# A change to a kernel

A Trainium2 kernel in raw Bass for eight cores. Each change is traced through the code before it is run; then its result is given, and at the end why.

## The inputs

From the reference program:

~~~python
kernel_name = 'mk_vit_tower_cls_d2_tok_img512_r4_559c61'
~~~

The reference program's inputs, by name, type and shape, before any split over the cores:

~~~text
x: float32 [8, 32, 32, 29]
cls_tok: float32 [1, 1, 128]
L0_tok_W: float32 [29, 128]
L0_attn_Wq: float32 [128, 512]
L0_attn_Wk: float32 [128, 512]
L0_attn_Wv: float32 [128, 1024]
L0_attn_Wo: float32 [1024, 128]
L0_attn_bo: float32 [128]
L0_attn_gamma: float32 [128]
L0_attn_beta: float32 [128]
L0_ffn_W_q: float32 [128, 1024]
L0_ffn_keys: float32 [8, 64, 2, 64]
L0_ffn_down_embed: float32 [16384, 128]
L0_ffn_up_embed: float32 [16384, 128]
L1_attn_kernel: float32 [3, 128, 128]
L1_ffn_r_w1: float32 [128, 32]
L1_ffn_r_b1: float32 [32]
L1_ffn_r_w2: float32 [32, 3]
L1_ffn_r_b2: float32 [3]
L1_ffn_wq0: float32 [128, 128]
L1_ffn_wk0: float32 [128, 128]
L1_ffn_wv0: float32 [128, 128]
L1_ffn_wo0: float32 [128, 128]
L1_ffn_wq1: float32 [128, 128]
L1_ffn_wk1: float32 [128, 64]
L1_ffn_wv1: float32 [128, 64]
L1_ffn_wo1: float32 [128, 128]
L1_ffn_wq2: float32 [128, 128]
L1_ffn_wk2: float32 [128, 16]
L1_ffn_wv2: float32 [128, 16]
L1_ffn_wo2: float32 [128, 128]
~~~

## The kernel

This version passes the check below. Parts that the changes do not touch are left out, as marked.

~~~python
import math
from contextlib import ExitStack
import numpy as np
import concourse.bass as bass
from concourse import mybir
FP32 = mybir.dt.float32
I32 = mybir.dt.int32
FR = mybir.dt.float32r
ALU = mybir.AluOpType
ACT = mybir.ActivationFunctionType
AX = mybir.AxisListType.X
CORES = 8
IMAGES = 2
SEQ = 1025
F = 29
D = 128
H0, K0 = 8, 64
NE_HEADS, NKEYS, DKEY, TOPK = 8, 64, 64, 16
H1, K1 = 8, 16
KV_OPTS = (8, 4, 1)
RH = D // 4
T = 114
NT = 9
SP = T * NT
CH = 342
NC = SP // CH
LAST = SEQ - (NT - 1) * T
BANK = 512
RUN = [TOPK // (i + 1) for i in range(TOPK)]
START = [sum(RUN[:i]) for i in range(TOPK)]
NCAND = sum(RUN)
SINGLES = next(i for i in range(TOPK) if RUN[i] == 1)
REMOVED = -3.0e38
UNITS = H0 * NT
# ... lines 35 to 76 left out
def post_steps(slot, place):
    found = []
    for g in range(GROUPS - 1):
        k = 3 * (slot - post_slot(g)) + place
# ... lines 81 to 85 left out
def look_steps(slot):
    return [(lt, step) for lt in range(LOOKS_IN) for step in range(len(LOOK_AT)) if tile_slot(lt) + LOOK_AT[step] == slot]
def pool_steps(slot):
    return [(lt, step) for step in (3, 2, 0, 1) for lt in range(LOOKS_IN) if tile_slot(lt) + POOL_AT[step] == slot]
def look_exps(slot):
    return [lt for lt in range(LOOKS_IN) if slot == tile_slot(lt) + 9]
def lookahead_jobs():
    jobs = [(-1, 0, "k", 0, c) for c in range(NC)] + [(-1, 0, "q", 0, 0)] + [(-1, 0, "m", 0, c) for c in range(4)]
    for s in range(STREAM + LAST_SLOTS):
        if s % 3 == 0 and 0 <= s // 3 - 3 < ALL_CHUNKS:
            jobs.append((s, 0, "o", 0, s // 3 - 3))
        for p, slots in enumerate(OWN_KEYS):
            if s in slots[:NC]:
                jobs.append((s, 0, "k", p + 1, slots.index(s)))
# ... lines 100 to 103 left out
        if s % 6 in (2, 4, 5) and 0 <= (s - PEER_KEYS) // 6 < 4:
            jobs.append((s, 0, "k", 4 + (s - PEER_KEYS) // 6, (2, 4, 5).index(s % 6)))
# ... lines 106 to 110 left out
        if s in SETUP_SLOTS:
            jobs.append((s, 2, "w", 0, SETUP_SLOTS.index(s)))
# ... lines 113 to 117 left out
            if s == look_slot(g) + 1 and g < GROUPS_IN:
                jobs.append((s, 2, "d", 0, g))
        for kind, slots in (("e", OWN_WEIGHTS_T), ("u", OWN_EXPERTS), ("y", OWN_TOKENS)):
            if s in slots:
                jobs.append((s, 2, kind, 0, slots.index(s)))
        jobs += [(s, 2, "s", 0, 2 * lt + side) for lt in range(LOOKS_IN + 1) for side in range(2)
                 if s == tile_slot(lt) + 3 * side]
# ... lines 125 to 158 stand in the diff
    return job[2] in "kq"
def pairs_before(i):
    return sum(is_pair(job) for job in JOBS[:i])
def projections_before(i):
    return sum(job[2] in "kqv" for job in JOBS[:i])
def job_of(kind, n, c):
    return next(i for i in range(len(JOBS)) if JOBS[i][2:] == (kind, n, c))
def moves_of(i):
    return 4 if JOBS[i][2] == "k" else 8
def moved_through(i):
    n = pairs_before(i)
    return 16 * sum(moves_of(k) for k in range(i + 1) if is_pair(JOBS[k]) and (n - pairs_before(k)) % STAGED == 0)
def job_bank(i):
    return i if i < FIRST_JOBS else 7
def vit_kernel(nc, x, cls_tok, W, Wq, Wk, Wv, Wo, bo, gamma, beta, W_q, keys, down, up, qkv,
               r_w1, r_b1, r_w2, r_b2, wq, wk, wv, wo, pe, out):
    ctx = ExitStack()
    with ctx:
        def sb(name, shape, dt=FP32):
            return ctx.enter_context(nc.sbuf_tensor(name, shape, dt))
        def signal(name):
            return ctx.enter_context(nc.semaphore(name))
        ps = ctx.enter_context(nc.psum_tensor("ps", [128, 8 * BANK], FP32))
        def banks(first, n, p, w):
            return ps[0:p, first * BANK:(first + n) * BANK].rearrange("p (n w) -> p n w", n=n)[:, :, 0:w]
        ident = sb("ident", [128, 128])
        sum_row = sb("sum_row", [128, 128])
        marks = sb("marks", [128, 3, 2, K1])
# ... lines 187 to 216 left out
        chosen = sb("chosen", [128, 3 * D + 2 * H1 * 4 * K1])
        w_sel = chosen[:, 0:3 * D]
        w_thrice = chosen[:, 3 * D:].rearrange("p (n h r c) -> p n h r c", n=2, h=H1, r=4)
        xnT_look = chosen[:, 0:SP]
        look_qT = chosen[:, 0:NE_HEADS * 2 * DKEY]
        wo_sel = sb("wo_sel", [128, 2, D])
# ... lines 223 to 226 left out
        xnT = sb("xnT", [D, SP])
# ... lines 228 to 247 left out
        stage = sb("stage", [128, 2048])
# ... lines 249 to 273 left out
        o2T = big[:, o:o + 2 * SP].rearrange("p (g s) -> p g s", g=2)
        o += 2 * SP
        p2 = big[0:T, o:o + 8 * CH].rearrange("p (r j q) -> p r j q", r=4, j=2)
        o = max(o + 8 * CH, 2 * SP + NT * D + 4 * SP)
        q4, o = place("q4", o, [128, 4, SP], FR)
        head_rows = (slice(0, 64), slice(64, T))
        k4, o = place("k4", o, [128, 4, SP], FR)
# ... lines 281 to 284 left out
        v2, o = place("v2", o, [T, NT, H1, 32])
        top = sb("top", [T, 2, 2, NE_HEADS, TOPK])
        sims = sb("sims", [T, 2, NE_HEADS * NKEYS])
        cand = stage[0:T, 0:2 * NE_HEADS * NCAND].rearrange("p (r h c) -> p r h c", r=2, h=NE_HEADS)
        left = stage[0:T, 2 * NE_HEADS * NCAND:4 * NE_HEADS * NCAND].rearrange("p (r h c) -> p r h c", r=2, h=NE_HEADS)
# ... lines 290 to 294 left out
        wexpT = stage[0:NCAND, 0:SP]
        value_sb = stage[0:T, 4 * NE_HEADS * NCAND:4 * NE_HEADS * NCAND + 3 * D].rearrange("p (j d) -> p j d", j=3)
# ... lines 297 to 374 left out
        mean_ready = signal("mean_ready")
        r1_ps = signal("r1_ps")
        r1_ready = signal("r1_ready")
        r2_ps = signal("r2_ps")
        route_in = signal("route_in")
        route_exp = signal("route_exp")
# ... lines 381 to 388 stand in the diff
        build_read = signal("build_read")
# ... lines 390 to 395 stand in the diff
        xsum_ready = signal("xsum_ready")
        ksum_ps = signal("ksum_ps")
        s3_ps = signal("s3_ps")
        p3_ready = signal("p3_ready")
        pv3_quad = signal("pv3_quad")
        pads_zero = signal("pads_zero")
        o3_sb = signal("o3_sb")
# ... lines 403 to 413 left out
        def _(sp):
# ... lines 415 to 417 left out
            def load_image(b):
# ... lines 419 to 422 left out
                sp.dma_start(xin[0:LAST, NT - 1, :], xb[T * (NT - 1) - 1:SEQ - 1, :]).then_inc(x_loaded, 16)
# ... lines 424 to 440 left out
            load_late(stage[0:NKEYS, 0:1024].rearrange("k (h c) -> k h c", h=NE_HEADS),
                 keys.rearrange("h k s d -> k h (s d)"))
            for dst, src in ((stage[:, 1024:1152], down), (w_up, up)):
# ... lines 444 to 458 left out
            def move_keys(i, pair, c):
                if pair >= 4:
                    sp.wait_ge(score_ps, 2 * PHASE + 6 * (pair - 4) + 6)
                for j, rows in enumerate((low, high)):
                    to = (2 * pair % H0 + j, slice(CH * c, CH * (c + 1)))
                    move(i, k_all[low, to[0], to[1]], pair_high, rows)
                    move(i, k_all[high, to[0], to[1]], pair_rest, rows)
            def move_queries(i, pair):
                if pair >= 2:
                    sp.wait_ge(score_ps, 6 * (pair - 1))
                for j, rows in enumerate((low, high)):
                    for half in (low, high):
                        move(i, q_high[half, 2 * (pair % 2) + j, :], pair_high, rows)
                        move(i, q_rest[half, 2 * (pair % 2) + j, :], pair_rest, rows)
            for i, (_, _, kind, pair, c) in enumerate(JOBS):
# ... lines 474 to 479 left out
            def load_routes():
                sp.wait_ge(routes_free, 1)
                for i, nkv in enumerate(KV_OPTS):
                    sp.dma_start(w_all[:, i, 0:D], wq[i]).then_inc(routes_loaded, 16)
                    for hh in range(H1):
                        kv = hh * nkv // H1
                        for first, w in ((D, wk), (2 * D, wv)):
                            sp.dma_start(w_all[:, i, first + K1 * hh:first + K1 * (hh + 1)],
                                         w[i][:, kv * K1:(kv + 1) * K1]).then_inc(routes_loaded, 16)
                        sp.dma_start(wo_all[32 * (hh % 4):32 * (hh % 4) + K1, i, hh // 4, :],
                                     wo[i][hh * K1:(hh + 1) * K1, :]).then_inc(routes_loaded, 16)
            def finish():
                for c in range(NC):
                    first, end = 3 * c, min(3 * c + 3, NT - 1)
                    sp.wait_ge(ring_read, through_ring("out", c, 0))
                    sp.dma_start(out[T * first:T * end, :].rearrange("(t p) d -> p t d", p=T),
                                 y[:, first:end, :]).then_inc(stored, 16)
                sp.dma_start(out[T * (NT - 1):SEQ, :], y[0:LAST, NT - 1, :]).then_inc(stored, 16)
# ... lines 498 to 500 left out
        ROUTE_LOADS = 16 * len(KV_OPTS) * (1 + 3 * H1)
        @block.gpsimd
        def _(pool):
# ... lines 504 to 508 left out
            nc.gpsimd.memset(mring[:, :, SEQ:SP], 0.0).then_inc(pool_setup, 1)
# ... lines 510 to 512 left out
            nc.gpsimd.affine_select(out=sum_row[:].rearrange("p (j c) -> p j c", c=32),
                                    in_=sum_row[:].rearrange("p (j c) -> p j c", c=32),
                                    compare_op=ALU.not_equal, fill=1.0, base=-K1,
                                    pattern=[[-32, 4], [0, 32]], channel_multiplier=1)
            for n, (first, width) in enumerate(((2 * K1, K1), (K1, K1), (3 * K1, 2))):
                nc.gpsimd.affine_select(out=marks[:, n, :, 0:width], in_=marks[:, n, :, 0:width],
# ... lines 519 to 558 left out
            def add_values(cc):
                image, c, _ = block_of(cc)
# ... lines 561 to 576 left out
            def lookup_after():
                for t in range(LOOKS_IN, TILES + 2):
# ... lines 579 to 586 left out
                    if t == LOOKS_IN + 3:
                        link(nc.gpsimd.memset(v2[:], 0.0))
                        nc.gpsimd.memset(v2[:, :, :, K1:K1 + 1], 1.0).then_inc(pads_zero, 1)
            stream()
            pool.wait_ge(pv_done, ALL_CHUNKS)
            nc.gpsimd.memset(p1ring[:, :, SEQ:SP], 0.0).then_inc(p1_pads, 1)
# ... lines 593 to 601 left out
        def _(act):
            def copy(dst, src):
                return nc.scalar.activation(dst, src, ACT.Copy)
            def normed_T(k, dst, first):
                act.wait_ge(xnT_ps[k], 1)
                copy(dst[:].rearrange("p (c w) -> p c w", c=NC), banks(first, 3, D, CH)).then_inc(xnT_ready[k], 1)
            def summed_T(k, n):
# ... lines 609 to 614 left out
                copy(xnT[:, SEQ:SP], ps[:, (NC - 1) * BANK + SEQ - last_:(NC - 1) * BANK + CH]).then_inc(xnT_ready[k], 1)
            def patches(n):
                act.wait_ge(xT_ps, n)
                copy(xinT.rearrange("p (c w) -> p c w", c=NC), banks(0, 3, F, CH)).then_inc(xT_ready, 1)
            def sims_out(n):
# ... lines 620 to 622 left out
                copy(sims[:, n % 2, :], ps[0:T, 7 * BANK:8 * BANK]).then_inc(sim_sb, 1)
# ... lines 624 to 631 left out
            def look_tokens(g):
                act.wait_ge(tokens_ps, NC + g + 1)
                c = g % NC
                copy(xnT_look[:, CH * c:CH * (c + 1)], ps[:, 7 * BANK:7 * BANK + CH]).then_inc(tokens_sb, 1)
# ... lines 636 to 638 left out
            def weights_T(n):
                act.wait_ge(wexpT_ps, n)
                copy(wexpT.rearrange("p (c w) -> p c w", c=NC), banks(3, 3, NCAND, CH)).then_inc(wexpT_sb, 1)
            def stream():
                def values_out(cc):
                    at = 3 * cc % UNITS
# ... lines 645 to 652 left out
                def high_part(i):
                    _, _, kind, n, c = JOBS[i]
# ... lines 655 to 658 left out
                    if kind == "m":
                        act.wait_ge(fuse_ps, c + 1)
                        dst = (w_vT[:], w_vo[:])[c // 2][:, 4 * (c % 2):4 * (c % 2) + 4, :]
                        bank = ps[:, job_bank(i) * BANK:(job_bank(i) + 1) * BANK]
                        copy(dst.rearrange("p h n -> p (h n)"), bank).then_inc(fuse_sb, 1)
# ... lines 664 to 666 left out
                    if kind == "t":
                        act.wait_ge(tokens_ps, c + 1)
                        copy(xnT_peer[:, CH * c:CH * (c + 1)], ps[:, 7 * BANK:7 * BANK + CH]).then_inc(tokens_sb, 1)
# ... lines 670 to 674 left out
                    if kind == "e":
                        act.wait_ge(own_wexpT_ps, c + 1)
                        copy(xnT[0:NCAND, CH * c:CH * (c + 1)],
# ... lines 678 to 681 left out
                    if kind == "y":
                        act.wait_ge(xnT_ps[2], c + 1)
                        copy(xnT[:, CH * c:CH * (c + 1)], ps[:, 7 * BANK:7 * BANK + CH]).then_inc(xnT_ready[2], 1)
                        return
                    if kind == "w":
# ... lines 687 to 690 left out
                        copy(dst, ps[:, 7 * BANK:7 * BANK + dst.shape[1]]).then_inc(setup_sb, 1)
                        return
                    act.wait_ge(job_ps, projections_before(i) + 1)
                    bank = ps[:, job_bank(i) * BANK:(job_bank(i) + 1) * BANK]
                    if kind == "v":
                        if n >= H0:
                            act.wait_ge(pv_done, 2 * H0 + n - H0 + 1)
                        copy(v_all[:, n % H0, 3 * c:3 * c + 3, :].rearrange("p t d -> p (t d)"),
                             bank[0:T, 0:3 * D]).then_inc(high_done, 1)
                    else:
                        staged = pairs_before(i)
                        if staged >= STAGED:
                            earlier = next(k for k in range(i) if is_pair(JOBS[k]) and pairs_before(k) == staged - STAGED)
                            act.wait_ge(moved[staged % STAGED], moved_through(earlier))
                        copy(pair_high[:, staged % STAGED, :], bank[:, 0:CH]).then_inc(high_done, 1)
                for i in jobs_at(-1, 0):
                    high_part(i)
                for s in range(STREAM + LAST_SLOTS):
                    if s < STREAM:
# ... lines 710 to 712 left out
                        copy(ring[:, s % 2, :].rearrange("p (c w) -> p c w", c=NC),
                             banks(0, 3, T, CH)).then_inc(score_sb, 1)
# ... lines 715 to 717 left out
                    if 0 <= u < STREAM:
                        act.wait_ge(masked, u + 1)
                        nc.scalar.activation(mring[:, u % 3, 0:SEQ], mring[:, u % 3, 0:SEQ], ACT.Exp,
# ... lines 721 to 723 left out
                    if (s - 8) % 3 == 0 and 0 <= c < ALL_CHUNKS:
# ... lines 725 to 727 left out
                        copy(oT[:, c % 2, :], ps[:, 6 * BANK:6 * BANK + CH]).then_inc(oT_ready, 1)
# ... lines 729 to 731 left out
                    if 0 <= u < STREAM:
# ... lines 733 to 737 left out
                        copy(dst[:, :, :, T * j:T * (j + 1)],
                             banks(3, 3, T, CH).rearrange("p i (k q) -> p i k q", k=3)).then_inc(probT_sb, 1)
# ... lines 740 to 745 left out
            def second_projections():
                act.wait_ge(q1_ps, 1)
                nc.scalar.activation(q1T.rearrange("p (c w) -> p c w", c=NC), banks(0, 3, D, CH),
                                     ACT.Copy, scale=0.125).then_inc(q1_act, 1)
                act.wait_ge(q1_ps, 2)
                copy(k1T.rearrange("p (c w) -> p c w", c=NC), banks(3, 3, D, CH)).then_inc(k1_ready, 1)
                act.wait_ge(q1_ps, 3)
                copy(v1.rearrange("p (c j) d -> p c (j d)", c=NC), banks(0, 3, T, 3 * D)).then_inc(q1_act, 1)
            def look_and_attend():
                left = TILES - LOOKS_IN
                for s in range(NT + 1):
                    u = s - 1
                    if 0 <= u:
# ... lines 759 to 761 left out
                        copy(pt1[:, u % 2, :, :].rearrange("p (i k) q -> p i (k q)", i=NC),
                             banks(3, 3, T, CH)).then_inc(p1T_sb, 1)
                    if s < NT:
# ... lines 765 to 767 left out
                        nc.scalar.activation(p1ring[:, s % 2, 0:SEQ], ps[0:T, 0:SEQ], ACT.Exp,
# ... lines 769 to 780 left out
            def routed_setup():
# ... lines 782 to 785 left out
                for i, (kind, g, c) in enumerate(BUILDS):
# ... lines 787 to 789 left out
                    dst = qk_high[:, "qk".index(kind), CH * c:CH * (c + 1)]
                    src = ps[:, i % BUILD_BANKS * BANK:i % BUILD_BANKS * BANK + CH]
                    if kind == "q":
                        copy(dst, src).then_inc(build_high, 1)
                    else:
                        nc.scalar.activation(dst, src, ACT.Identity, bias=mark[:, 2:3],
                                             scale=1.0).then_inc(build_high, 1)
# ... lines 797 to 803 stand in the diff
                        kk = LAST if m % NT == NT - 1 else T
                        for n in (2 * m, 2 * m + 1):
# ... lines 806 to 812 stand in the diff
            def load(dst, src):
                NLOAD[0] += 16
                act.dma_start(dst, src).then_inc(loaded, 16)
            load(w_vo[:], Wv.rearrange("m (h d) -> m h d", h=H0))
            load(bo_t[:], bass.AP(bo.tensor, 0, [[0, T], [1, D]]))
            load(w_o0[:], Wo.rearrange("(h d) n -> d h n", h=H0))
            patches(1)
            patches(2)
            normed_T(0, xnT, 3)
# ... lines 822 to 827 left out
            copy(w_qT, ps[:, 7 * BANK:7 * BANK + D]).then_inc(q1_act, 1)
# ... lines 829 to 833 left out
        def _(dve):
            dve.wait_ge(pool_setup, 2)
            nc.vector.tensor_copy(rank[:], rank_i[:])
            nc.vector.reduce_max(mark[:], marks[:].rearrange("p n j c -> p n (j c)"),
                                 axis=AX).then_inc(dve_setup, 1)
# ... lines 839 to 887 left out
            def row_max(first, dst):
                return nc.vector.tensor_reduce(dst, ps[0:T, first:first + SEQ], axis=AX, op=ALU.max, negate=True)
            def beside_stream(s):
# ... lines 891 to 895 left out
                elif 0 <= s - RSTD_SLOT < RSTD_STEPS:
                    link(rstd_step(s - RSTD_SLOT, LN_EPS))
                elif 0 <= s - NORM_SLOT < NT:
# ... lines 899 to 902 left out
                elif s == TOKENS_SLOT + 5:
# ... lines 904 to 922 left out
            def own_step(s, place):
                if s == OWN_WEIGHTS and place == 0:
                    expert_weights(1)
                elif s in OWN_ADDS and place == 0:
                    c = OWN_ADDS.index(s)
# ... lines 928 to 931 left out
                elif s - 1 in OWN_ADDS and place == 1:
                    c = OWN_ADDS.index(s - 1)
# ... lines 934 to 984 left out
            def stream():
# ... lines 986 to 995 left out
                for s in range(STREAM + LAST_SLOTS):
                    early = s // 3 - 2
                    if s % 3 == 0 and SCALED <= early < ALL_CHUNKS:
                        at = 3 * early % UNITS
                        dve.wait_ge(prob_ready, 3 * early + 3)
                        nc.vector.reciprocal(rrec[:, at:at + 3], rowsum[:, at:at + 3]).then_inc(over_sums_ready, 1)
# ... lines 1002 to 1011 left out
                    if s % 3 == 0 and 0 <= cc < SCALED:
                        at = 3 * cc % UNITS
# ... lines 1014 to 1053 left out
            def best_of_tile(t):
                after = [0, 0]
                for half in range(3):
                    for side in range(2):
# ... lines 1058 to 1062 left out
                        else:
                            dve.wait_ge(dve_seq, after[side])
# ... lines 1065 to 1096 left out
            def over_heads(n):
                dve.wait_ge(wnorm_ready, n + 1)
                nc.vector.reduce_sum(wexp[:, n // NT, n % NT, :], prob_of(n).rearrange("p h c -> p c h"),
                                     axis=AX).then_inc(heads_added, 1)
# ... lines 1101 to 1163 left out
            def add_attended():
# ... lines 1165 to 1175 left out
                link(nc.vector.tensor_scalar(rs[0:LAST, NT - 1:NT], ps[0:LAST, 7 * BANK + NT - 1:7 * BANK + NT],
                                             -1.0, None, ALU.mult))
                nc.vector.reduce_max(small[0:T, 2:3], rs, axis=AX).then_inc(rs_part, 1)
                dve.wait_ge(rs_all, 1)
                link(nc.vector.scalar_tensor_tensor(eq, rs, small[0:T, 4:5], rank[:], ALU.is_equal, ALU.mult))
                nc.vector.reduce_max(small[0:T, 3:4], eq, axis=AX).then_inc(rs_part, 1)
# ... lines 1182 to 1188 left out
            def routed_setup():
                dve.wait_ge(xnT_ready[4], 2)
                nc.vector.tensor_scalar(small[:, 9:10], token_sums[:, 1, 0:1], token_sums[:, 1, 1:2], 1.0 / SEQ,
# ... lines 1192 to 1198 left out
                link(nc.vector.reduce_max(small[0:1, 12:13], lg, axis=AX))
# ... lines 1200 to 1203 left out
                link(nc.vector.reduce_max(small[0:1, 12:13], lg, axis=AX))
# ... lines 1205 to 1219 left out
                choose(w_sel, [w_all[:, i, :] for i in range(3)])
                for n, scale in enumerate((1.0 / math.sqrt(K1), 1.0)):
                    src = w_sel[:, D * n:D * (n + 1)].rearrange("p (h a c) -> p h a c", h=H1, a=1)
                    last = nc.vector.tensor_scalar(w_thrice[:, n, :, 0:3, :], src.broadcast_to([D, H1, 3, K1]),
                                                   scale, None, ALU.mult)
                last.then_inc(wsel_ready, 1)
                for i, (kind, g, c) in enumerate(BUILDS):
                    dve.wait_ge(build_high, i + 1)
                    part = slice(CH * c, CH * (c + 1))
                    sign = q_sign if kind == "q" else k_sign
                    nc.vector.scalar_tensor_tensor(
# ... lines 1231 to 1250 stand in the diff
                p, c = stage // NC, stage % NC
                tiles = slice(6 * c, 6 * c + 6)
                def of(v):
                    return v[:].rearrange("p (g n) -> p g n", g=4)[:, 2 * p:2 * p + 2, tiles]
                thirds = third_max.rearrange("p (g n) c -> p g n c", g=4)[:, 2 * p:2 * p + 2, tiles, :]
                link(nc.vector.tensor_reduce(of(rowmax), thirds, axis=AX, op=ALU.min))
                link(nc.vector.tensor_copy(of(max_high), of(rowmax)))
                heads = mpad[:, 2 * p:2 * p + 2, 3 * c:3 * c + 3, :].rearrange("p g t (j m) -> p g (t j) m", j=2)
# ... lines 1259 to 1276 stand in the diff
                                            ALU.add).then_inc(ring_read, 1)
                elif kind == "sum":
                    over = small[0:T, 20:20 + 3 * 4]
                    nc.vector.reciprocal(over, bank[0:T, 0:3 * 4]).then_inc(ring_read, 1)
                    dve.wait_ge(ring_read, r + 1)
                    nc.vector.tensor_copy(over_sums.rearrange("p (n c) -> p n c", c=32),
                                          over.rearrange("p (n a) -> p n a", a=1).broadcast_to([T, 12, 32])
                                          ).then_inc(over_ready, 1)
                elif kind == "norm":
                    part = (slice(None), n // NC, slice(CH * (n % NC), CH * (n % NC + 1)))
                    nc.vector.tensor_tensor(o2T[part], o2T[part], bank[:, 0:CH], ALU.mult).then_inc(ring_read, 1)
                else:
                    tiles = (slice(None), slice(3 * n, 3 * n + 3), slice(None))
                    nc.vector.tensor_tensor(y[tiles].rearrange("p t d -> p (t d)"), bank[0:T, 0:3 * D],
                                            h[tiles].rearrange("p t d -> p (t d)"), ALU.add).then_inc(ring_read, 1)
            def first_tokens(dst, n):
                dve.wait_ge(tok_ready, n)
                nc.vector.tensor_tensor(wide(dst), banks(0, 3, T, 3 * D), wide(base), ALU.add).then_inc(tok_read, 1)
# ... lines 1295 to 1308 left out
            link(nc.vector.tensor_tensor(wide(h_new), banks(3, 3, T, 3 * D), wide(h_new), ALU.add))
# ... lines 1310 to 1317 left out
        def _(pe_):
            def mm(out_, lhsT, rhs, start=True, stop=True):
                return nc.tensor.matmul(out_, lhsT, rhs, start=start, stop=stop)
            def look_weights(c):
# ... lines 1322 to 1326 left out
                if c < 2:
                    for n in range(4):
                        at = (4 * c + n) * 128
                        last = nc.tensor.transpose(ps[:, first + n * 128:first + (n + 1) * 128],
                                                   look_q[:, at:at + 128], ident[:])
                elif c == 2:
                    for hh in range(NE_HEADS):
                        last = nc.tensor.transpose(ps[:, first + hh * NKEYS:first + (hh + 1) * NKEYS],
                                                   stage[0:NKEYS, hh * 128:(hh + 1) * 128], ident[0:NKEYS, 0:NKEYS])
                elif c == 3:
                    last = nc.tensor.transpose(ps[:, first:first + NCAND], stage[0:NCAND, 1024:1152],
                                               ident[0:NCAND, 0:NCAND])
                else:
                    rows = slice(DKEY * (c - 4), DKEY * (c - 3))
                    for hh in range(NE_HEADS):
                        last = mm(ps[:, first + hh * NKEYS:first + (hh + 1) * NKEYS],
                                  look_qT[rows, hh * 128:(hh + 1) * 128], look_keysT[rows, hh * NKEYS:(hh + 1) * NKEYS])
                last.then_inc(setup_ps, 1)
            def three_chunks(first, lhsT, rhs):
                for c in range(NC):
                    last = mm(ps[0:lhsT.shape[1], (first + c) * BANK:(first + c) * BANK + CH], lhsT,
                              rhs[:, CH * c:CH * (c + 1)])
                return last
            def tokens_T(src, width, first=0):
                for t in range(NT):
                    at = (first + t // 3) * BANK + (t % 3) * T
                    last = nc.tensor.transpose(ps[0:width, at:at + T], src[:, t, :], ident[0:T, 0:T])
                return last
            def by_token(first, xT_, rhs):
                for t in range(NT):
                    at = (first + t // 3) * BANK + (t % 3) * D
                    last = mm(ps[0:T, at:at + D], xT_[:, T * t:T * (t + 1)], rhs)
# ... lines 1359 to 1370 left out
            def similarities(n):
                t, side = n // 2 % NT, n % 2
                mm(ps[0:T, 7 * BANK:8 * BANK], xnT_look[:, T * t:T * (t + 1)],
# ... lines 1374 to 1379 left out
            def fuse_weights(i, c):
# ... lines 1381 to 1383 left out
                for n in range(4):
# ... lines 1385 to 1388 left out
                    else:
                        last = mm(dst, w_vT[:, hh, :], w_o0[:, hh, :])
                last.then_inc(fuse_ps, 1)
            def stream():
                def wait_bank(i):
# ... lines 1394 to 1397 left out
                    elif kind == "o":
# ... lines 1399 to 1421 left out
                def own_job(kind, c):
# ... lines 1423 to 1430 left out
                    elif kind == "u":
                        pe_.wait_ge(own_wexpT_sb, c + 1)
                        for t in tiles:
                            last = mm(ps[0:T, first + D * (t % 3):first + D * (t % 3 + 1)],
                                      xnT[0:NCAND, T * t:T * (t + 1)], w_up[:])
# ... lines 1436 to 1442 left out
                def job(i):
                    _, _, kind, n, c = JOBS[i]
                    if i >= FIRST_JOBS:
                        wait_bank(i)
                    if kind == "o":
                        pe_.wait_ge(oT_ready, c + 1)
                        for j in range(3):
                            at = 7 * BANK + j * D
                            last = nc.tensor.transpose(ps[0:T, at:at + D], oT[:, c % 2, T * j:T * (j + 1)], ident[:])
# ... lines 1452 to 1473 left out
                    bank = ps[:, job_bank(i) * BANK:(job_bank(i) + 1) * BANK]
                    if kind == "v":
                        if (n, c) == (0, 0):
                            pe_.wait_ge(fuse_sb, 4)
                        src = xnT_peer if n >= H0 else xnT
                        for j in range(3):
                            t = 3 * c + j
                            last = mm(bank[0:T, j * D:(j + 1) * D], src[:, T * t:T * (t + 1)], w_vo[:, n % H0, :])
                    elif kind == "k":
                        p = n % 4
                        src = xnT_peer if n >= 4 else xnT
                        last = mm(bank[:, 0:CH], w_k0[:, 2 * K0 * p:2 * K0 * (p + 1)], src[:, CH * c:CH * (c + 1)])
                    else:
                        image, c, head = block_of(2 * n)
                        src = xnT_peer if image else xnT
                        last = mm(bank[:, 0:CH], w_q0[:, K0 * head:K0 * (head + 2)], src[:, CH * c:CH * (c + 1)])
# ... lines 1490 to 1494 left out
                for s in range(STREAM + LAST_SLOTS):
                    if s < STREAM:
# ... lines 1497 to 1505 left out
                        for n, q_part in enumerate((q_high, q_rest)):
                            for c in range(NC):
                                last = mm(ps[0:T, c * BANK:c * BANK + CH],
# ... lines 1509 to 1514 left out
                    if 0 <= cc < ALL_CHUNKS:
# ... lines 1516 to 1523 left out
                        for kt in range(3 * j, 3 * j + 3):
                            last = mm(ps[:, 6 * BANK:6 * BANK + CH], v_all[:, head, kt, :],
                                      pt_whole[:, cc % 2, CH * kt:CH * (kt + 1)],
                                      start=(kt == 0), stop=(kt == NT - 1))
# ... lines 1528 to 1532 left out
                    if 0 <= u < STREAM:
# ... lines 1534 to 1536 left out
                        for kt in range(NT):
                            at = (3 + kt // 3) * BANK + (kt % 3) * T
                            last = nc.tensor.transpose(ps[0:T, at:at + T], mring[:, u % 3, T * kt:T * (kt + 1)],
                                                       ident[0:T, 0:T])
                        last.then_inc(probT_ps, 1)
                    for i in jobs_at(s, 2):
                        job(i)
            def values(m):
                gc, kt = m // NT, m % NT
# ... lines 1546 to 1556 stand in the diff
            def look_hidden(g):
                for j in range(3):
                    t = 3 * (g % NC) + j
                    at = 7 * BANK + j * NCAND
                    last = mm(ps[0:T, at:at + NCAND], xnT_look[:, T * t:T * (t + 1)], w_down[:])
                last.then_inc(hexp_ps, 1)
            def look_tokens(g):
# ... lines 1564 to 1571 left out
            def second_projections():
                pe_.wait_ge(xnT_ready[2], NC)
                three_chunks(0, w_a1[:, 0, :], xnT).then_inc(q1_ps, 1)
                three_chunks(3, w_a1[:, 1, :], xnT).then_inc(q1_ps, 1)
                pe_.wait_ge(q1_act, 1)
                by_token(0, xnT, w_a1[:, 2, :]).then_inc(q1_ps, 1)
                pe_.wait_ge(q1_act, 2)
            def look_and_attend():
                left = TILES - LOOKS_IN
                pe_.wait_ge(k1_ready, 1)
                for s in range(NT + 2):
                    if s < NT:
                        if s >= 1:
                            pe_.wait_ge(p1_ready, s)
                        for c0, c1 in ((0, 512), (512, 1024), (1024, SEQ)):
                            last = mm(ps[0:T, c0:c1], q1T[:, T * s:T * (s + 1)], k1T[:, c0:c1])
                        last.then_inc(s1_ps, 1)
                    u = s - 1
                    if 0 <= u < NT:
# ... lines 1591 to 1595 left out
                        for kt in range(NT):
                            at = (3 + kt // 3) * BANK + (kt % 3) * T
                            last = nc.tensor.transpose(ps[0:T, at:at + T], p1ring[:, u % 2, T * kt:T * (kt + 1)],
# ... lines 1599 to 1601 left out
                    if 0 <= u < NT:
# ... lines 1603 to 1605 left out
                        for kt in range(NT):
                            last = mm(ps[0:T, 6 * BANK:6 * BANK + D], pt1[:, u % 2, kt, :], v1[:, kt, :],
                                      start=(kt == 0), stop=(kt == NT - 1))
# ... lines 1609 to 1626 left out
            def row_sums():
# ... lines 1628 to 1631 left out
                mm(ps[:, 6 * BANK:6 * BANK + 1], w_a1[:, 1, :], small[:, 8:9]).then_inc(ksum_ps, 1)
                pe_.wait_ge(ksum_ready, 1)
                pe_.wait_ge(q1_act, 3)
                mm(ps[:, 6 * BANK:6 * BANK + 1], w_qT, small[:, 6:7]).then_inc(ksum_ps, 1)
                pe_.wait_ge(ksum_ready, 2)
                for t in range(NT):
                    last = mm(ps[0:T, 7 * BANK + t:7 * BANK + t + 1], xnT[:, T * t:T * (t + 1)], small[:, 7:8])
                last.then_inc(rs_ps, 1)
            def routed_setup():
                normed_T(4, 0)
                pe_.wait_ge(mean_ready, 1)
                mm(ps[0:RH, 6 * BANK:6 * BANK + 1], rw1[:], small[:, 9:10]).then_inc(r1_ps, 1)
                pe_.wait_ge(r1_ready, 1)
                mm(ps[0:1, 7 * BANK:7 * BANK + 3], small[0:RH, 10:11], rw2[:]).then_inc(r2_ps, 1)
                pe_.wait_ge(onehot, 1)
                mm(ps[:, 6 * BANK:6 * BANK + 3], ones1[:], small[0:1, 50:53]).then_inc(onehot_ps, 1)
                pe_.wait_ge(wsel_ready, 1)
                for i, (kind, g, c) in enumerate(BUILDS):
                    if i >= BUILD_BANKS:
                        pe_.wait_ge(build_read, i - BUILD_BANKS + 1)
                    w = w_thrice[:, "qk".index(kind), 2 * g:2 * g + 2, :, :].rearrange("p h r c -> p (h r c)")
                    mm(ps[:, i % BUILD_BANKS * BANK:i % BUILD_BANKS * BANK + CH], w,
# ... lines 1654 to 1678 stand in the diff
                        last = nc.tensor.transpose(bank[:, T * i:T * (i + 1)], mpad[:, n, 3 * c + i, :], ident[0:T, 0:T])
                elif kind == "sum":
                    pe_.wait_ge(o3_sb, n + 1)
                    heads = sum_row[:].rearrange("p (j c) -> p j c", c=32)[:, :, 0]
                    for i in range(3):
                        t = 3 * (n % NC) + i
                        last = mm(bank[0:T, 4 * i:4 * i + 4], o2T[:, n // NC, T * t:T * (t + 1)], heads)
                elif kind == "norm":
                    pe_.wait_ge(over_ready, n + 1)
                    for i in range(3):
                        last = nc.tensor.transpose(bank[:, T * i:T * (i + 1)], stage[0:T, 128 * i:128 * (i + 1)],
                                                   ident[0:T, 0:T])
                else:
                    pe_.wait_ge(ring_read, through_ring("norm", NC + n, 0))
                    for i in range(3):
                        t = 3 * n + i
                        for g in range(2):
                            last = mm(bank[0:T, D * i:D * (i + 1)], o2T[:, g, T * t:T * (t + 1)], wo_sel[:, g, :],
# ... lines 1697 to 1725 stand in the diff
            patches(2)
            normed_T(0, 3)
            pe_.wait_ge(tok_read, 2)
            pe_.wait_ge(loaded, NLOAD[0])
            stream()
            second_projections()
            look_and_attend()
# ... lines 1733 to 1741 left out
def position_table():
    position = np.arange(2 * (SEQ - 1), dtype=np.float32)[:, None]
    div_term = np.exp(np.arange(0, D, 2, dtype=np.float32) * (-math.log(10000.0) / D))
    pe = np.zeros((2 * (SEQ - 1), D), dtype=np.float32)
# ... lines 1746 to 1748 left out
    table[1:SEQ] = pe[:SEQ - 1]
    return table
def kernel(**inputs):
# ... lines 1752 to 1760 left out
    out = nc.dram_tensor("out", (SEQ, D), FP32, kind="ExternalOutput").ap()
    a = [aps[n] for n in _INS]
    last = a[19:]
# ... lines 1764 to 1769 left out
~~~

## The check

Each version is built for the chip and then run in the instruction-level simulator with its race detector on. The run must end, and the outputs must be finite and agree with the reference within bounds. A version can fail by a data race, a semaphore race, a deadlock, NaN or inf, wrong values, a read of memory that it has not written, or a refusal by the build. The simulator fills memory that was never written with NaN and refuses most reads of bytes that still belong to an earlier tile.

## Change 1, to the kernel above

~~~diff
--- before.py
+++ after.py
@@ -125,34 +125,45 @@
     return jobs
 JOBS = lookahead_jobs()
 FIRST_JOBS = sum(job[0] < 0 for job in JOBS)
-def ring_items():
-    def maxima(stage):
-        p, c = stage // NC, stage % NC
-        units = [(g * NT + t) * 2 + j for g in (2 * p, 2 * p + 1) for t in range(3 * c, 3 * c + 3) for j in range(2)]
-        return [("max", n, part) for n in units for part in range(NC)]
-    items = [(-1,) + item for item in maxima(0)]
-    for stage in range(STAGES2):
-        after = maxima(stage + 1) if stage + 1 < STAGES2 else []
-        slot = max(NT * stage - 2, -1)
-        items += [(slot,) + item for item in after[:AHEAD]]
-        items += [(slot, "shift", g, stage % NC) for g in (2 * (stage // NC), 2 * (stage // NC) + 1)]
-        later = after[AHEAD:]
-        items += [(NT * stage + k * (NT - 2) // len(later),) + item for k, item in enumerate(later)]
-    items += [(min(NT * (n + 1) + 2, QUADS + 1), "sum", n, 0) for n in range(STAGES2)]
-    items += [(min(NT * (n + 1) + 3, QUADS + 1), "norm", n, 0) for n in range(STAGES2)]
-    items += [(min(NT * (NC + c + 1) + 4, QUADS + 1), "out", c, 0) for c in range(NC)]
-    return sorted(items, key=lambda item: item[0])
+def maxima(stage):
+    p, c = stage // NC, stage % NC
+    return [("max", g * NT + t, part) for g in (2 * p, 2 * p + 1) for t in range(3 * c, 3 * c + 3) for part in range(NC)]
+def shift(stage, n):
+    return [("shift", 2 * (stage // NC) + n, stage % NC)] if stage < STAGES2 else []
+def slot_items(m):
+    stages = [maxima(stage) for stage in range(STAGES2)] + [[], []]
+    items = []
+    if m < 0:
+        for k, item in enumerate(stages[0]):
+            items += [item] + ([("v", k // 6, 0)] if k % 6 == 5 else [])
+        ahead = stages[1][:AHEAD]
+        return items + ahead[:2] + shift(0, 0) + ahead[2:3] + shift(0, 1) + ahead[3:]
+    stage, r = m // NT, m % NT
+    if m < QUADS:
+        own = stages[stage + 1][AHEAD + 2 * r:AHEAD + 2 * r + 2] if r < 7 else stages[stage + 2][2 * r - 14:2 * r - 12]
+        items += [("score", 2 * m, 0)] + own[:1] + [("score", 2 * m + 1, 0)]
+        items += (shift(stage + 1, 1) if r == 8 else []) + own[1:]
+    if 1 <= m <= QUADS:
+        items += [("values", m - 1, 0)]
+    items += shift(stage + 1, 0) if r == 7 else []
+    items += [("sum", n, 0) for n in range(STAGES2) if m == min(NT * (n + 1) + 2, QUADS + 1)]
+    items += [("norm", n, 0) for n in range(STAGES2) if m == min(NT * (n + 1) + 3, QUADS + 1)]
+    return items + [("out", c, 0) for c in range(NC) if m == min(NT * (NC + c + 1) + 4, QUADS + 1)]
 AHEAD = 4
 STAGES2 = 2 * NC
 PASS1 = 4 * NT * 2
 QUADS = 2 * NC * NT
-RING = ring_items()
+PLAN = [item for m in range(-1, QUADS + 2) for item in slot_items(m)]
+PAIRED = [item for item in PLAN if item[0] in ("max", "score")]
+RING = [item for item in PLAN if item[0] not in ("max", "score", "values")]
 BUILDS = [(kind, g, c) for g in range(4) for kind in "qk" for c in range(NC)]
 BUILD_BANKS = 5
 def through_ring(*item):
-    return 1 + next(r for r in range(len(RING)) if RING[r][1:] == item)
-def items_at(slot):
-    return [r for r, item in enumerate(RING) if item[0] == slot]
+    return 1 + RING.index(item)
+def paired_before(k, kind):
+    return sum(item[0] == kind for item in PAIRED[:k])
+def pair_banks(*item):
+    return 2 * (PAIRED.index(item) % 3)
 def jobs_at(slot, place):
     return [i for i, job in enumerate(JOBS) if job[:2] == (slot, place)]
 def is_pair(job):
@@ -381,8 +392,6 @@
         onehot = signal("onehot")
         onehot_ps = signal("onehot_ps")
         wsel_ready = signal("wsel_ready")
-        v2_ps = signal("v2_ps")
-        v2_ready = signal("v2_ready")
         build_ps = signal("build_ps")
         over_ready = signal("over_ready")
         build_high = signal("build_high")
@@ -390,6 +399,8 @@
         m_ready = signal("m_ready")
         ring_ps = signal("ring_ps")
         ring_read = signal("ring_read")
+        max_ps = signal("max_ps")
+        max_read = signal("max_read")
         routes_free = signal("routes_free")
         routes_loaded = signal("routes_loaded")
         thrice_zero = signal("thrice_zero")
@@ -797,7 +808,7 @@
             def result_chunk(gc):
                 g, c = gc // NC, gc % NC
                 act.wait_ge(pv3_quad, (gc + 1) * NT)
-                copy(o2T[:, g, CH * c:CH * (c + 1)], ps[:, 4 * BANK:4 * BANK + CH]).then_inc(o3_sb, 1)
+                copy(o2T[:, g, CH * c:CH * (c + 1)], ps[:, 6 * BANK:6 * BANK + CH]).then_inc(o3_sb, 1)
             def routed_attention():
                 for m in range(QUADS + 1):
                     if m < QUADS:
@@ -806,7 +817,7 @@
                             act.wait_ge(s3_ps, n + 1)
                             if n >= 4:
                                 act.wait_ge(pv3_quad, n // 2 - 1)
-                            nc.scalar.activation(p2[0:kk, n % 4, :, :], banks(2 * (n % 2), 2, kk, CH),
+                            nc.scalar.activation(p2[0:kk, n % 4, :, :], banks(pair_banks("score", n, 0), 2, kk, CH),
                                                  ACT.Exp).then_inc(p3_ready, 1)
                     if m > 0 and m % NT == 0:
                         result_chunk(m // NT - 1)
@@ -1231,20 +1242,14 @@
                         (q4 if kind == "q" else k4)[0:T, g, part], qk_high[0:T, "qk".index(kind), part].bitcast(FP32),
                         sign[0:T, :], ps[0:T, i % BUILD_BANKS * BANK:i % BUILD_BANKS * BANK + CH],
                         ALU.mult, ALU.add).then_inc(build_read, 1)
-                for r, item in enumerate(RING):
-                    ring_step(r, *item[1:])
-                    if item[1:] == ("shift", 0, 0):
-                        routed_values()
+                for item in PLAN:
+                    if item[0] == "max":
+                        pair_max(*item[1:])
+                    elif item in RING:
+                        ring_step(*item)
+                    if item == ("shift", 3, 0):
                         choose(wo_sel[:].rearrange("p g n -> p (g n)"),
                                [wo_all[:, i, :, :].rearrange("p g n -> p (g n)") for i in range(3)])
-            def routed_values():
-                dve.wait_ge(pads_zero, 1)
-                dve.wait_ge(v2_ps, NC)
-                for c in range(NC):
-                    last = nc.vector.tensor_copy(
-                        v2[:, 3 * c:3 * c + 3, :, 0:K1],
-                        ps[0:T, c * BANK:c * BANK + 3 * D].rearrange("p (t h c) -> p t h c", t=3, h=H1))
-                last.then_inc(v2_ready, 1)
             over_sums = stage[0:T, 0:3 * 128]
             third_max = stage[0:T, SP + CH:SP + CH + NC * PASS1].rearrange("p (n c) -> p n c", c=NC)
             def stage_max(stage):
@@ -1259,18 +1264,26 @@
                 nc.vector.tensor_copy(heads[:, :, :, 3 * K1], of(max_high).bitcast(FP32))
                 nc.vector.tensor_tensor(heads[:, :, :, 3 * K1 + 1], of(rowmax), of(max_high).bitcast(FP32),
                                         ALU.subtract).then_inc(m_ready, 1)
-            def ring_step(r, kind, n, c):
+            def pair_max(u, part):
+                k = paired_before(PAIRED.index(("max", u, part)), "max")
+                width = min(CH, SEQ - CH * part)
+                dve.wait_ge(max_ps, k + 1)
+                nc.vector.tensor_reduce(third_max[:, 2 * u:2 * u + 2, part],
+                                        banks(pair_banks("max", u, part), 2, T, width), axis=AX, op=ALU.max,
+                                        negate=True).then_inc(max_read, 1)
+                g, t = u // NT, u % NT
+                if (g % 2, t % 3, part) == (1, 2, NC - 1):
+                    dve.wait_ge(max_read, k + 1)
+                    stage_max(g // 2 * NC + t // 3)
+            def ring_step(kind, n, c):
+                r = RING.index((kind, n, c))
                 dve.wait_ge(ring_ps, r + 1)
-                bank = ps[:, (5 + r % 3) * BANK:(6 + r % 3) * BANK]
-                if kind == "max":
-                    width = min(CH, SEQ - CH * c)
-                    last = nc.vector.tensor_reduce(third_max[:, n, c:c + 1], bank[0:T, 0:width], axis=AX, op=ALU.max,
-                                                   negate=True)
-                    last.then_inc(ring_read, 1)
-                    g, t, j = n // (2 * NT), n // 2 % NT, n % 2
-                    if (g % 2, t % 3, j, c) == (1, 2, 1, NC - 1):
-                        dve.wait_ge(ring_read, r + 1)
-                        stage_max(g // 2 * NC + t // 3)
+                bank = ps[:, 7 * BANK:8 * BANK]
+                if kind == "v":
+                    dve.wait_ge(pads_zero, 1)
+                    nc.vector.tensor_copy(v2[:, 3 * n:3 * n + 3, :, 0:K1],
+                                          bank[0:T, 0:3 * D].rearrange("p (t h c) -> p t h c", t=3, h=H1)
+                                          ).then_inc(ring_read, 1)
                 elif kind == "shift":
                     part = slice(CH * c, CH * (c + 1))
                     nc.vector.tensor_tensor(q4[0:T, n, part], bank[0:T, 0:CH], q4[0:T, n, part].bitcast(FP32),
@@ -1546,11 +1559,11 @@
                 kk = LAST if kt == NT - 1 else T
                 pe_.wait_ge(p3_ready, 2 * m + 2)
                 if m == 0:
-                    pe_.wait_ge(v2_ready, 1)
+                    pe_.wait_ge(ring_read, through_ring("v", NC - 1, 0))
                 if kt == 0 and gc >= 1:
                     pe_.wait_ge(o3_sb, gc)
                 for j in range(4):
-                    last = mm(ps[32 * j:32 * j + 32, 4 * BANK:4 * BANK + CH],
+                    last = mm(ps[32 * j:32 * j + 32, 6 * BANK:6 * BANK + CH],
                               v2[0:kk, kt, 4 * (gc // NC) + j, :], p2[0:kk, 2 * (m % 2) + j // 2, j % 2, :],
                               start=(kt == 0), stop=(kt == NT - 1))
                 last.then_inc(pv3_quad, 1)
@@ -1654,25 +1667,37 @@
                        xnT[:, CH * c:CH * (c + 1)]).then_inc(build_ps, 1)
                 pe_.wait_ge(build_read, len(BUILDS))
                 pe_.wait_ge(pads_zero, 1)
-                for r in items_at(-1):
-                    ring_item(r)
-                    if r % 6 == 5 and r // 6 < NC:
-                        for t in range(r // 6 * 3, r // 6 * 3 + 3):
-                            at = t // 3 * BANK + t % 3 * D
-                            last = mm(ps[0:T, at:at + D], xnT[:, T * t:T * (t + 1)], w_sel[:, 2 * D:3 * D])
-                        last.then_inc(v2_ps, 1)
-            def in_thirds(items, split):
-                a, b = (len(items) // 3, 2 * len(items) // 3) if split else (0, 0)
-                return items[:a], items[a:b], items[b:]
-            def ring_item(r):
-                _, kind, n, c = RING[r]
-                if r >= 3:
-                    pe_.wait_ge(ring_read, r - 2)
-                bank = ps[:, (5 + r % 3) * BANK:(6 + r % 3) * BANK]
-                if kind == "max":
-                    g, t, j = n // (2 * NT), n // 2 % NT, n % 2
-                    rows = head_rows[j]
-                    last = mm(bank[0:T, 0:CH], q4[rows, g, T * t:T * (t + 1)], k4[rows, g, CH * c:CH * (c + 1)])
+            def pair_free(k):
+                if k >= 3 and PAIRED[k - 3][0] == "max":
+                    pe_.wait_ge(max_read, paired_before(k - 2, "max"))
+                elif k >= 3:
+                    pe_.wait_ge(p3_ready, paired_before(k - 2, "score"))
+            def pair_max(u, part):
+                pair_free(PAIRED.index(("max", u, part)))
+                g, t, first = u // NT, u % NT, pair_banks("max", u, part)
+                for j, rows in enumerate(head_rows):
+                    at = (first + j) * BANK
+                    last = mm(ps[0:T, at:at + CH], q4[rows, g, T * t:T * (t + 1)], k4[rows, g, CH * part:CH * (part + 1)])
+                last.then_inc(max_ps, 1)
+            def pair_scores(n):
+                gc, kt = n // 2 // NT, n // 2 % NT
+                g, c, first = 2 * (gc // NC) + n % 2, gc % NC, pair_banks("score", n, 0)
+                kk = LAST if kt == NT - 1 else T
+                pair_free(PAIRED.index(("score", n, 0)))
+                pe_.wait_ge(ring_read, through_ring("shift", g, c))
+                for j, rows in enumerate(head_rows):
+                    at = (first + j) * BANK
+                    last = mm(ps[0:kk, at:at + CH], k4[rows, g, T * kt:T * kt + kk], q4[rows, g, CH * c:CH * (c + 1)])
+                last.then_inc(s3_ps, 1)
+            def ring_item(kind, n, c):
+                r = RING.index((kind, n, c))
+                if r >= 1:
+                    pe_.wait_ge(ring_read, r)
+                bank = ps[:, 7 * BANK:8 * BANK]
+                if kind == "v":
+                    for i in range(3):
+                        t = 3 * n + i
+                        last = mm(bank[0:T, D * i:D * (i + 1)], xnT[:, T * t:T * (t + 1)], w_sel[:, 2 * D:3 * D])
                 elif kind == "shift":
                     pe_.wait_ge(m_ready, n // 2 * NC + c + 1)
                     for i in range(3):
@@ -1697,29 +1722,15 @@
                                       start=(g == 0), stop=(g == 1))
                 last.then_inc(ring_ps, 1)
             def routed_attention():
-                for m in range(QUADS + 2):
-                    thirds = in_thirds(items_at(m), m < QUADS)
-                    if m < QUADS:
-                        gc, kt = m // NT, m % NT
-                        c = gc % NC
-                        pe_.wait_ge(ring_read, through_ring("shift", 2 * (gc // NC) + 1, c))
-                        kk = LAST if kt == NT - 1 else T
-                        for n in (2 * m, 2 * m + 1):
-                            if n >= 2:
-                                pe_.wait_ge(p3_ready, n - 1)
-                            for j in range(2):
-                                g = 2 * (gc // NC) + n % 2
-                                at = (2 * (n % 2) + j) * BANK
-                                rows = head_rows[j]
-                                last = mm(ps[0:kk, at:at + CH], k4[rows, g, T * kt:T * kt + kk],
-                                          q4[rows, g, CH * c:CH * (c + 1)])
-                            last.then_inc(s3_ps, 1)
-                            for r in thirds[n - 2 * m]:
-                                ring_item(r)
-                    if 1 <= m <= QUADS:
-                        values(m - 1)
-                    for r in thirds[2]:
-                        ring_item(r)
+                for item in PLAN:
+                    if item[0] == "max":
+                        pair_max(*item[1:])
+                    elif item[0] == "score":
+                        pair_scores(item[1])
+                    elif item[0] == "values":
+                        values(item[1])
+                    else:
+                        ring_item(*item)
             pe_.wait_ge(pool_setup, 2)
             patches(1)
             pe_.wait_ge(tok_read, 1)
~~~

### Trace

1. The diff, hunk by hunk.
 - Schedule: `slot_items`, `PLAN`, `PAIRED`, `RING`, `through_ring`, `paired_before` and `pair_banks` replace `ring_items` and `items_at`.
 - Signals: `v2_ps`, `v2_ready` leave; `max_ps`, `max_read` arrive.
 - ACT: `result_chunk` reads bank 6 instead of 4; the exp reads `pair_banks("score", n, 0)`.
 - DVE: walks `PLAN`. `routed_values` becomes ring kind "v", and `choose(wo_sel)` moves from shift (0,0) to shift (3,0). `pair_max` reduces two banks into `third_max[:, 2u:2u+2, part]`, and the ring uses bank 7 only.
 - PE: `values` writes bank 6 and waits `ring_read` for v2. New functions are `pair_free`, `pair_max`, `pair_scores` and `ring_item`, and `routed_attention` walks `PLAN`.

2. Are all maxima issued once? Each stage has 2·3·3 = 18. Slot -1 takes stage 0's 18 and stage 1's first 4. In stage s, r=0..6 takes `[4+2r:6+2r]` of stage s+1, which is 4..17, and r=7,8 take 0..3 of stage s+2. The list has 6+2 entries, so m=53 (stage 5, r=8) indexes entry 7, which is empty and legal. At m=54,55 `own` is not evaluated. `AHEAD`, `STAGES2` and `QUADS` are bound before `PLAN` calls the function. Complete.

3. Do shifts follow their maxima? Slot -1 has shift (0,0) and (1,0) after all 18 maxima. Later, stage s+1 finishes its maxima at r=6, `shift(stage+1,0)` comes at the end of r=7 and `shift(stage+1,1)` in r=8. The DVE calls `stage_max` at `(g % 2, t % 3, part) == (1, 2, NC - 1)`, the last tuple of `maxima`. So `m_ready` reaches stage+1 before PE's `wait_ge(m_ready, n // 2 * NC + c + 1)` is needed. At stage 5, `shift(6, ..)` is empty.

4. Does a shift change `q4` that a max still reads? Shift (g,c) writes columns 342c..342c+341 of group g. The maxima that read those columns are exactly the tiles 3c..3c+2 of that stage, all read before `m_ready`. The maxima running ahead are in another column chunk or another group pair. No overlap.

5. Bank reuse in the three pairs. Positions k use banks 0-1, 2-3, 4-5. `pair_free(k)` waits for k-3: k=3 waits `max_read >= paired_before(1,"max")` = 1. k=22, score 0, waits for max 19, so `max_read >= 20`. k=23 is a max waiting `max_read >= 21`. At k=25 the predecessor is score 0, so `p3_ready >= 1`. In the score-only tail k-3 is score n-3 and the wait is `p3_ready >= n-2`. The ACT reads the same `pair_banks` and increments once per n in order. Every reader is covered.

6. The first three pairs have no wait. Banks 0-4 are covered by `wait_ge(build_read, len(BUILDS))`. Bank 5 was also the first ring bank of the passing version, unguarded at r=0, and builds never touch it. Its earlier use lies before the setup chain, whose `wsel_ready` came from DVE work that follows the attention-1 phase. Banks 6 and 7 last held the router's outputs, consumed before `wsel_ready`.

7. Ring on one bank. PE item r waits `ring_read >= r`. Do all kinds increment once? v, shift, sum (reciprocal), norm and out each carry one `then_inc(ring_read, 1)`. The sum's second op uses `over_ready`. SP's `through_ring("out", c, 0)` matches the tuple form. One engine increments, so no count is ambiguous.

8. Deadlock in PE/ACT/DVE. At m=9 ACT does exps 18,19, needing `pv3_quad >= 8` (values(7), issued in slot 8). Then chunk 0 needs 9, values(8) in slot 9, which PE reaches since its max waits need only exps 17 and 18. Slot 10: the max after score 21 waits exp 20, needing `pv3_quad >= 9` and chunk 0, both available. values(9) waits `o3_sb >= 1`, given. Last: values(53) in slot 54, chunk 5 at ACT m=54, sum 5, norm 5 and out 2 in slot 55 in that order. Does a score wait on a shift after it? Scores 18,19 wait shifts (0,1) and (1,1), in slots 7 and 8. DVE walks the same order as PE. No cycle.

9. Bank 6. The four 32-row outputs are separate quadrants. The Trainium skill's PSUM page puts the zero region per bank × quadrant, so `start` on j=1 does not clear j=0's bits. Nothing else uses bank 6 then, and the next group's start waits `o3_sb`. Accumulation survives the intervening pairs in other banks.

10. Shapes. `banks(.., 2, T, width)` is [114,2,342] or 341 for part 2; 3·342-1025 = 1, so the pad column is excluded. The output is [114,2]; u=35 ends at 72 = `PASS1`. `third_max` ends at 1368+216 = 1584 of 2048. One PSUM input on the DVE, legal. `stage_max` reads after `wait_ge(max_read, k + 1)`, so the DVE's own read-after-write is guarded.

11. v2: DVE waits `pads_zero`, then copies 384 columns into tiles 3n..3n+2. PE's values(0) waits `through_ring("v", 2, 0)` = 3. `v2` is placed apart from `q4` and `k4`, and the builds that read `w_thrice` and `xnT` are complete or unaffected. The ring orders the bank. Closed.

12. `choose(wo_sel)` at shift (3,0), slot 26. First reader: out 0 in slot 40, after norm 3 in slot 39, whose `ring_read` comes from a later DVE op. In time. Could its inputs change meanwhile? Between slots -1 and 26 the sums 0 and 1 write `small[0:T, 20:32]` and `over_sums`, and `p2` and `o2T` are written. Where `choose` reads its selectors and where `wo_all` lies are in left-out lines, so this stays a residual risk with nothing printed against it.

13. `over_sums`: sum n+1 is written after its `ring_ps`, which PE issues after norm n's transposes. The skill's TensorE page says matmuls complete in program order. Sum 4/norm 4 lie in slots 47/48, sum 5/norm 5 in 55. Ordered.

14. Weighing: the riskiest printed access is PE overwriting a pair bank that ACT or DVE reads, and `pair_free` closes it with the right count for both kinds. The late `choose` is the only open point, and no printed line shows an overwrite. The forecast is a pass.

Verdict before the run: it passes the check (chance of passing: 80 in 100).

### Result

The version passed the check. It also gave the right result on a Trainium2 chip.

## Why change 1 passed

A near version read memory that it had not written, or went out of bounds:

~~~text
RuntimeError: Attempt to read data for sbuf tensor wo_sel (id: 34) accessed memory that's uninitialized
~~~

From that version to this one:

~~~diff
--- before.py
+++ after.py
@@ -1248,5 +1248,5 @@
                     elif item in RING:
                         ring_step(*item)
-                    if item == ("shift", 3, NC - 1):
+                    if item == ("shift", 3, 0):
                         choose(wo_sel[:].rearrange("p g n -> p (g n)"),
                                [wo_all[:, i, :, :].rearrange("p g n -> p (g n)") for i in range(3)])
~~~

One place that is easy to break is the moved `choose(wo_sel...)`. It used to follow `("shift", 0, 0)` and now follows `("shift", 3, 0)`. The reader is PE's "out" item, `last = mm(..., wo_sel[:, g, :], ...)`.

With `NC` = 3, `slot_items` puts `("shift", 3, 0)` in slot 26 (stage 2, r = 8) and `("out", 0, 0)` in slot 40. Before out 0, PE waits `ring_read >= through_ring("norm", NC + n, 0)`, which is norm 3 in slot 39. DVE walks the same `PLAN` and gives that increment after it has issued `choose`, so `wo_sel` is written first.

The near version tests for `("shift", 3, NC - 1)`, which is `("shift", 3, 2)`. That item exists, but in slot 44 (stage 4, r = 8). DVE must pass out 0 before it reaches the item, and passing it means waiting for `ring_ps` from PE's matmul. That matmul therefore always reads `wo_sel` before any write. The message names `wo_sel` as uninitialized.

The deciding rule is from the code: the shared order of `PLAN` must place the write before the awaited norm item. The wait counts ring items and knows nothing of `wo_sel`. The near version on a chip: not run.

The trace in hindsight. The forecast was right. Step 12 decided it: `choose` in slot 26, first reader out 0 in slot 40, after norm 3 in slot 39; all three recount. One detail in step 1 is false: it lists `ring_item` among the new functions, but the diff rewrites an existing function of that name; nothing rests on it. Step 12 left open whether the selectors and `wo_all` change before slot 26, because those lines are left out; the right result in the simulator and on the chip shows no such harm in these runs. Step 6 rested partly on left-out lines for the earlier use of bank 5. Step 14 ranked the pair banks above `choose` as the riskiest access, while the near version shows that a `choose` placed after its reader, in slot 44 instead of before norm 3 in slot 39, fails.

To carry over. When a one-time buffer write by compute instructions is hooked to an item of a schedule that two engines walk, compute the slot of that item and of the first reader, and check that the reader's wait is met only with an increment on compute work queued after the write on the same engine, or on the write itself.
